# Splitting each Q/K projection into two half-groups over separate pipeline slots, and moving the slots of the next batch's layernorm transposes

A Trainium2 kernel in raw Bass, reviewed for correctness before it was run.

## The reference

~~~python
import numpy as np
import jax
import jax.numpy as jnp
def _softmax(x, axis=-1):
    return jax.nn.softmax(x, axis=axis)
def _gelu(x):
    return jax.nn.gelu(x, approximate=True)
def _silu(x):
    return jax.nn.silu(x)
def _sigmoid(x):
    return jax.nn.sigmoid(x)
def _layernorm(x, axis=-1, eps=1e-5):
    m = jnp.mean(x, axis=axis, keepdims=True)
    v = jnp.var(x, axis=axis, keepdims=True)
    return (x - m) / jnp.sqrt(v + eps)
def _scatter_add(tgt, idx, src, axis=0):
    return tgt.at[idx].add(src)
def _segment_sum(src, seg, n):
    return jax.ops.segment_sum(src, seg, n)
kernel_name = 'mk_adj_preln_d1_adj_512_c73bf2'
def setup_inputs(seed: int = 0):
    np.random.seed(seed)
    _w = jnp.asarray
    def _rec_inputs():
        import jax
        import jax.numpy as jnp
        _gk = jax.random.key(seed)
        x = -0.0002928 + 1 * jax.random.normal(jax.random.fold_in(_gk, 1), (16, 1024, 512), jnp.float32)
        _w = (1.0 + jnp.arange(1024, dtype=jnp.float32)) ** -0.5
        _w = _w / _w.mean()
        _pij = jnp.clip(0.0078125 * _w[:, None] * _w[None, :], 0.0, 1.0)
        _a = jax.random.uniform(jax.random.fold_in(_gk, 2), (1024, 1024)) < _pij
        _a = jnp.logical_or(_a, jnp.eye(1024, dtype=bool))
        _af = _a.astype(jnp.float32)
        adj = _af
        return x, adj
    x, adj = _rec_inputs()
    def _L0_gnn_setup():
        import jax, jax.numpy as jnp
        import numpy as np
        B, N, D = (4, 2048, 512)
        H, HD = (8, 64)
        key = jax.random.key(seed)
        ks = jax.random.split(key, 6)
        x = jax.random.normal(ks[0], (B, N, D), dtype=jnp.float32)
        adj = (jax.random.uniform(ks[1], (N, N)) < 0.1).astype(jnp.float32)
        adj = jnp.maximum(adj, jnp.eye(N, dtype=jnp.float32))
        s = 0.02
        Wq = jax.random.normal(ks[2], (D, H * HD), dtype=jnp.float32) * s
        Wk = jax.random.normal(ks[3], (D, H * HD), dtype=jnp.float32) * s
        Wv = jax.random.normal(ks[4], (D, H * HD), dtype=jnp.float32) * s
        bq = jnp.zeros((H * HD,), dtype=jnp.float32)
        bk = jnp.zeros((H * HD,), dtype=jnp.float32)
        bv = jnp.zeros((H * HD,), dtype=jnp.float32)
        return {'x': x, 'adj': adj, 'Wq': Wq, 'bq': bq, 'Wk': Wk, 'bk': bk, 'Wv': Wv, 'bv': bv}
    _L0_gnn_all = _L0_gnn_setup()
    _L0_gnn_in = {k: v for k, v in _L0_gnn_all.items() if k in ('Wq', 'bq', 'Wk', 'bk', 'Wv', 'bv', )}
    del _L0_gnn_all
    return {
        "x": x,
        "adj": adj,
        "L0_gnn_Wq": _L0_gnn_in["Wq"],
        "L0_gnn_bq": _L0_gnn_in["bq"],
        "L0_gnn_Wk": _L0_gnn_in["Wk"],
        "L0_gnn_bk": _L0_gnn_in["bk"],
        "L0_gnn_Wv": _L0_gnn_in["Wv"],
        "L0_gnn_bv": _L0_gnn_in["bv"],
    }
def reference(x, adj, L0_gnn_Wq, L0_gnn_bq, L0_gnn_Wk, L0_gnn_bk, L0_gnn_Wv, L0_gnn_bv):
    import jax
    import jax.numpy as jnp
    def _L0_gnn_ref(x, adj, Wq, bq, Wk, bk, Wv, bv):
        import jax, jax.numpy as jnp
        import numpy as np
        B, N, D = (4, 2048, 512)
        H, HD = (8, 64)
        b, n, _ = x.shape
        q = (x @ Wq + bq).reshape(b, n, H, HD)
        k = (x @ Wk + bk).reshape(b, n, H, HD)
        v = (x @ Wv + bv).reshape(b, n, H, HD)
        scores = jnp.einsum('bihd,bjhd->bhij', q, k) / jnp.sqrt(jnp.float32(HD))
        mask = jnp.where(adj == 0, jnp.float32(-1000000000.0), jnp.float32(0.0))
        scores = scores + mask[None, None, :, :]
        weights = jax.nn.softmax(scores, axis=-1)
        out = jnp.einsum('bhij,bjhd->bihd', weights, v)
        return out.reshape(b, n, H * HD)
    h = jnp.maximum(_layernorm(x, axis=-1), 0.0)
    x = x + _L0_gnn_ref(h, adj, L0_gnn_Wq, L0_gnn_bq, L0_gnn_Wk, L0_gnn_bk, L0_gnn_Wv, L0_gnn_bv)
    return x
_drawn_inputs = setup_inputs
def setup_inputs(seed=0):
    import zlib
    import numpy as np
    out = dict(_drawn_inputs(seed))
    spreads = {'L0_gnn_bq': (0.0, 0.8), 'L0_gnn_bk': (0.0, 0.8), 'L0_gnn_bv': (0.0, 0.1)}
    factors = {'L0_gnn_Wq': 7.476, 'L0_gnn_Wk': 6.99}
    for name, (base, spread) in spreads.items():
        noise = np.random.default_rng([zlib.crc32(name.encode()), seed]).standard_normal(out[name].shape)
        drawn = base * np.exp(spread * noise) if base else spread * noise
        out[name] = jnp.asarray(drawn.astype(out[name].dtype))
    for name, factor in factors.items():
        out[name] = (out[name] * factor).astype(out[name].dtype)
    return out
~~~

## The kernel before

This version passed the check below.

~~~python
from contextlib import ExitStack
import numpy as np
import concourse.bass as bass
from concourse import mybir
F32 = mybir.dt.float32
F32R = mybir.dt.float32r
BF16 = mybir.dt.bfloat16
ALU = mybir.AluOpType
ACT = mybir.ActivationFunctionType
AX = mybir.AxisListType
P = 128
B, N, D, H = 16, 1024, 512, 8
HD = D // H
C = D // P
NB = N // P
PAIRS = H // 2
GROUPS = 2 * H
GB = NB // 2
UNITS = GROUPS * NB
SBLOCKS = H * NB
SCALE = float(HD) ** -0.5
EPS = 1e-5
MASKED = 1.0e9
HALF = N // 2
RING = 8
LEAD = 5
LAG = 2
QK_AT = {32 * p + s: (p, k) for p in range(PAIRS) for k, s in enumerate((5, 9, 13, 17))}
HT_SLOTS = (83, 86, 88, 92, 96, 99, 103, 107)
HT_AT = {s: t for t, s in enumerate(HT_SLOTS)}
STATS_AT = {s - 4: t for t, s in enumerate(HT_SLOTS)}
V_FROM = UNITS - 6
V_AT = {V_FROM + j: (1, j) for j in range(6)} | {0: (0, 6), 1: (0, 7)}
V_SPLIT_AT = {s + 1: v for s, v in V_AT.items() if s + 1 < UNITS} | {0: (0, 5)}
XLN = 3
XLN_USES = [len(range(r, NB, XLN)) for r in range(XLN)]
def some(n):
    return not (isinstance(n, int) and n <= 0)
def adj_preln_kernel(nc, x, adj, Wq, bq, Wk, bk, Wv, bv, out):
    with ExitStack() as ctx:
        def sb(name, shape, dt=F32):
            return ctx.enter_context(nc.sbuf_tensor(name, shape, dt))
        def sem(name):
            return ctx.enter_context(nc.semaphore(name))
        wqk_dram = nc.dram_tensor("wqk_split", [PAIRS, P, 2 * C * 2 * P], F32, kind="Internal").ap()
        probs = sb("probs", [P, RING, N])
        mask = sb("mask", [P, NB, N], BF16)
        hT = sb("hT", [P, 2, C, N], F32R)
        vs = sb("vs", [P, NB, H, 2 * HD], F32R)
        qA = sb("qA", [P, N], F32R)
        k1A = sb("k1A", [P, N], F32R)
        k2A = sb("k2A", [P, N], F32R)
        qB = sb("qB", [P, 2, N], F32R)
        k1B = sb("k1B", [P, 2, N], F32R)
        k2B = sb("k2B", [P, 2, N], F32R)
        wv = sb("wv", [P, 2, C, D], F32R)
        wqk = sb("wqk", [P, 2, C, 2, P], F32R)
        pT = sb("pT", [P, 2, 2, GB * P], F32R)
        oT = sb("oT", [P, GB * P])
        xres = sb("xres", [P, 2, NB, P])
        xln = sb("xln", [P, XLN, D])
        proj = sb("proj", [P, HALF])
        vb = sb("vb", [P, D])
        bv_all = sb("bv_all", [P, D])
        bqk = sb("bqk", [P, 2, PAIRS])
        ident = sb("ident", [P, P])
        yparts = sb("yparts", [P, GB, 2, HD])
        y = sb("y", [P, GB, HD])
        negmax = sb("negmax", [P, RING])
        rowsum = sb("rowsum", [P, 2 * RING])
        rinv = sb("rinv", [P, 2, GB])
        bn = sb("bn", [P, XLN, nc.vector.BN_STATS_DIM])
        mv = sb("mv", [P, XLN, 2])
        rstd = sb("rstd", [P, XLN])
        negmean = sb("negmean", [P, XLN])
        minus_half = sb("minus_half", [P, 1])
        stage = probs[:, 0:6, :].rearrange("p a n -> p (a n)").rearrange(
            "p (w c n) -> p w c n", w=3, c=C)
        wqk_stage = vs[:, :, :, :].rearrange("p a h d -> p (a h d)").rearrange(
            "p (r w c l n) -> p r w c l n", r=PAIRS, w=2, c=C, l=2)
        S = ctx.enter_context(nc.psum_tensor("S", [P, 2, N], F32))
        T = ctx.enter_context(nc.psum_tensor("T", [P, 2, GB * P], F32))
        O = ctx.enter_context(nc.psum_tensor("O", [P, GB * P], F32))
        misc = ctx.enter_context(nc.psum_tensor("misc", [P, D], F32))
        w_in, adj_in, b_in = sem("w_in"), sem("adj_in"), sem("b_in")
        wv_split, wqk_split, wqk_stored = sem("wv_split"), sem("wqk_split"), sem("wqk_stored")
        w_hi, w_used = sem("w_hi"), sem("w_used")
        mask_made, mask_zero, consts, ident_zero = sem("mask_made"), sem("mask_zero"), sem("consts"), sem("ident_zero")
        bias_made = sem("bias_made")
        wqk_in = sem("wqk_in")
        xln_in = [sem(f"xln_in{r}") for r in range(XLN)]
        xres_in = [sem(f"xres_in{r}") for r in range(2)]
        stored = [sem(f"stored{r}") for r in range(2)]
        bn_done, mv_done, ln_part, ln_done = sem("bn_done"), sem("mv_done"), sem("ln_part"), sem("ln_done")
        h_turned, h_hi, h_lo = sem("h_turned"), sem("h_hi"), sem("h_lo")
        qk_mm, qk_evac, qk_ready = sem("qk_mm"), sem("qk_evac"), sem("qk_ready")
        qk_high, k_own, k_natural = sem("qk_high"), sem("k_own"), sem("k_natural")
        v_mm, v_biased, v_hi, v_ready = sem("v_mm"), sem("v_biased"), sem("v_hi"), sem("v_ready")
        scored, shifted, exped = sem("scored"), sem("shifted"), sem("exped")
        turned, p_hi, p_lo, contracted = sem("turned"), sem("p_hi"), sem("p_lo"), sem("contracted")
        inverted, y_copied = sem("inverted"), sem("y_copied")
        o_copied, o_turned, y_summed, y_scaled, y_added = (
            sem("o_copied"), sem("o_turned"), sem("y_summed"), sem("y_scaled"), sem("y_added"))
        dve_passed, gp_passed, sp_passed = sem("dve_passed"), sem("gp_passed"), sem("sp_passed")
        block = ctx.enter_context(nc.Block())
        def qk_buffers(pair, second):
            if not second:
                return qA[:, :], k1A[:, :], k2A[:, :]
            r = pair % 2
            return qB[:, r, :], k1B[:, r, :], k2B[:, r, :]
        def before(b, slot, is_y, last):
            uses = []
            for s in range(slot + 1):
                if s in V_AT and not (last and s >= V_FROM):
                    nxt, j = V_AT[s]
                    uses.append((s, False, v_biased, NB * (b + nxt) + j + 1))
                if s in QK_AT and not (last and QK_AT[s][0] == PAIRS - 1):
                    p, k = QK_AT[s]
                    uses.append((s, False, qk_evac, 4 * (PAIRS * b + p + 1) + k + 1))
                if s in HT_AT and not last:
                    uses.append((s, False, h_lo, NB * (b + 1) + HT_AT[s] + 1))
                if s % NB == LAG:
                    uses.append((s, True, y_copied, GROUPS * b + s // NB))
            at = [n for n, use in enumerate(uses) if use[:2] == (slot, is_y)][0]
            if at == 0:
                return v_biased, NB * b + 6
            return uses[at - 1][2:]
        @block.sync
        def _(sp):
            def load_xln(b, t):
                sp.sem_inc(sp_passed)
                sp.dma_start(xln[:, t % XLN, :], x[b, t * P:(t + 1) * P, :]).then_inc(xln_in[t % XLN], 16)
            def load_xres(b, p):
                sp.sem_inc(sp_passed)
                src = x[b].rearrange("(i t) c -> t i c", t=P)[:, :, p * P:(p + 1) * P]
                sp.dma_start(xres[:, p % 2], src).then_inc(xres_in[p % 2], 16)
            def load_wqk(p):
                sp.dma_start(wqk[:].rearrange("p w c l n -> p (w c l n)").bitcast(F32),
                             wqk_dram[p]).then_inc(wqk_in, 16)
            def store(b, p):
                sp.sem_inc(sp_passed)
                dst = out[b].rearrange("(i t) c -> t i c", t=P)[:, :, p * P:(p + 1) * P]
                sp.dma_start(dst, xres[:, p % 2]).then_inc(stored[p % 2], 16)
            for t in range(XLN):
                sp.dma_start(xln[:, t, :], x[0, t * P:(t + 1) * P, :]).then_inc(xln_in[t], 16)
            for w, src in enumerate((Wq, Wk, Wv)):
                sp.dma_start(stage[:, w], src.rearrange("(c p) n -> p c n", p=P)).then_inc(w_in, 16)
            for w, src in enumerate((bq, bk)):
                sp.dma_start(bqk[:, w, :], src.rearrange("(r p) -> p r", p=P),
                             allow_slow_non_contiguous=True).then_inc(b_in, 16)
            sp.dma_start(bv_all[:], bv.partition_broadcast(P)).then_inc(b_in, 16)
            sp.wait_ge(wqk_split, 4)
            sp.dma_start(wqk_dram.rearrange("r p n -> p r n"),
                         wqk_stage.rearrange("p r w c l n -> p r (w c l n)").bitcast(F32)).then_inc(wqk_stored, 16)
            sp.wait_ge(w_used, 1)
            sp.dma_start(probs[:, :, :], adj.rearrange("(i p) n -> p i n", p=P)).then_inc(adj_in, 16)
            sp.wait_ge(wqk_stored, 16)
            load_wqk(0)
            for t in range(XLN, NB):
                sp.wait_ge(h_turned, t - XLN + 1)
                load_xln(0, t)
            for p in range(2):
                load_xres(0, p)
            sp.wait_ge(qk_mm, 4)
            load_wqk(1)
            def body(b, first=False, last=False):
                for p in range(PAIRS):
                    if not (first and p == 0):
                        sp.wait_ge(y_added, 4 * (PAIRS * b + p))
                        if p == 0:
                            store(b - 1, PAIRS - 1)
                        else:
                            store(b, p - 1)
                        if not (last and p == PAIRS - 1):
                            r = (p + 1) % 2
                            sp.wait_ge(stored[r], 16 * (2 * b + (p + 1) // 2))
                            if p == PAIRS - 1:
                                load_xres(b + 1, 0)
                            else:
                                load_xres(b, p + 1)
                    if not (last and p >= PAIRS - 2):
                        sp.wait_ge(qk_mm, 4 * (PAIRS * b + p + 1) + 4)
                        load_wqk((p + 2) % PAIRS)
                    if last:
                        continue
                    if p == 1:
                        sp.wait_ge(h_turned, NB * (b + 1))
                        for t in range(XLN):
                            load_xln(b + 1, t)
                    if p == 2:
                        for t in range(XLN, NB):
                            sp.wait_ge(h_turned, NB * (b + 1) + t - XLN + 1)
                            load_xln(b + 1, t)
            body(0, first=True)
            with sp.Fori(1, B - 1) as b:
                body(b)
            body(B - 1, last=True)
            sp.wait_ge(y_added, GROUPS * B)
            store(B - 1, PAIRS - 1)
            for r in range(2):
                sp.wait_ge(stored[r], 16 * B * PAIRS // 2)
        @block.gpsimd
        def _(gp):
            gp.memset(ident[:], 0.0).then_inc(ident_zero, 1)
            gp.memset(minus_half[:], -0.5).then_inc(ident_zero, 1)
            gp.wait_ge(ident_zero, 2)
            gp.affine_select(out=ident[:], in_=ident[:], compare_op=ALU.not_equal, fill=1.0, base=0,
                             pattern=[[-1, P]], channel_multiplier=1).then_inc(consts, 1)
            def normalise(b, t):
                r, n = t % XLN, NB * b + t
                gp.wait_ge(mv_done, n + 1)
                gp.sem_inc(gp_passed)
                gp.tensor_scalar(rstd[:, r:r + 1], mv[:, r, 1:2], EPS, None, ALU.add).then_inc(ln_part, 1)
                gp.tensor_scalar(negmean[:, r:r + 1], mv[:, r, 0:1], -1.0, None, ALU.mult).then_inc(ln_part, 1)
                gp.wait_ge(ln_part, 3 * n + 2)
                gp.tensor_tensor(rstd[:, r:r + 1], rstd[:, r:r + 1], minus_half[:], ALU.pow).then_inc(ln_part, 1)
                gp.wait_ge(ln_part, 3 * n + 3)
                gp.sem_inc(gp_passed)
                gp.tensor_scalar(xln[:, r, :], xln[:, r, :], negmean[:, r:r + 1], rstd[:, r:r + 1],
                                 ALU.add, ALU.mult).then_inc(ln_done, 1)
            def split_v(b, j):
                gp.wait_ge(v_hi, NB * b + j + 1)
                v3 = vs[:, j, :, :].bitcast(F32)
                gp.tensor_tensor(vs[:, j, :, HD:], vb[:].rearrange("p (h d) -> p h d", h=H),
                                 v3[:, :, :HD], ALU.subtract).then_inc(v_ready, 1)
            def k_low(b, p, k):
                n = 4 * (PAIRS * b + p) + k
                cols = slice(k // 2 * HALF, (k // 2 + 1) * HALF)
                gp.wait_ge(k_own, n + 2)
                for second in range(2):
                    _, k1, k2 = qk_buffers(p, second)
                    rows = slice(HD * second, HD * second + HD)
                    gp.tensor_tensor(k2[rows, cols], proj[rows, :], k1[rows, cols].bitcast(F32),
                                     ALU.subtract).then_inc(k_natural, 1)
                    gp.wait_ge(k_natural, n + 1 + second)
                gp.sem_inc(gp_passed)
            def finish(b, g):
                n, p = GROUPS * b + g, (g // 4) % 2
                if some(n):
                    gp.wait_ge(y_added, n)
                gp.wait_ge(y_copied, n + 1)
                gp.tensor_tensor(y[:], yparts[:, :, 0], yparts[:, :, 1], ALU.add).then_inc(y_summed, 1)
                gp.wait_ge(inverted, n + 1)
                gp.wait_ge(y_summed, n + 1)
                gp.tensor_tensor(y[:], y[:], rinv[:, g % 2, :].unsqueeze(2).to_broadcast([P, GB, HD]),
                                 ALU.mult).then_inc(y_scaled, 1)
                gp.wait_ge(y_scaled, n + 1)
                if g % 4 == 0:
                    gp.wait_ge(xres_in[p], 16 * (2 * b + (g // 8) + 1))
                cols = HD * ((g // 2) % 2)
                dst = xres[:, p, GB * (g % 2):GB * (g % 2) + GB, cols:cols + HD]
                gp.tensor_tensor(dst, dst, y[:], ALU.add).then_inc(y_added, 1)
            for t in range(NB):
                normalise(0, t)
            for k in (0, 2):
                k_low(0, 0, k)
            for j in range(5):
                split_v(0, j)
            def body(b, first=False, last=False):
                for u in range(UNITS):
                    if u in STATS_AT and not last:
                        normalise(b + 1, STATS_AT[u])
                    if u in V_SPLIT_AT and not (last and u > V_FROM):
                        nxt, j = V_SPLIT_AT[u]
                        split_v(b + nxt, j)
                    if u - 1 in QK_AT and QK_AT[u - 1][1] % 2 == 0 and not (
                            last and QK_AT[u - 1][0] == PAIRS - 1):
                        k_low(b, QK_AT[u - 1][0] + 1, QK_AT[u - 1][1])
                    if u % NB == LAG and not (first and u == LAG):
                        if u == LAG:
                            finish(b - 1, GROUPS - 1)
                        else:
                            finish(b, u // NB - 1)
            body(0, first=True)
            with gp.Fori(1, B - 1) as b:
                body(b)
            body(B - 1, last=True)
            finish(B - 1, GROUPS - 1)
        @block.tensor
        def _(pe):
            def turn_h(b, t, free=None):
                pe.wait_ge(ln_done, NB * b + t + 1)
                if free:
                    pe.wait_ge(*free)
                for c in range(C):
                    mm = pe.transpose(misc[:, c * P:(c + 1) * P], xln[:, t % XLN, c * P:(c + 1) * P], ident[:])
                mm.then_inc(h_turned, 1)
            def project_qk(b, p, k, free):
                w, half = 1 - k % 2, k // 2
                pair = PAIRS * b + p
                cols = slice(half * HALF, (half + 1) * HALF)
                pe.wait_ge(h_lo, NB * (b + p // PAIRS) + GB * (half + 1))
                pe.wait_ge(wqk_in, 16 * (pair + 1))
                pe.wait_ge(*free)
                parts = [(c, wl, hl) for c in range(C) for wl, hl in ((0, 0), (0, 1), (1, 0))]
                for n, (c, wl, hl) in enumerate(parts):
                    mm = pe.matmul(misc[:], wqk[:, w, c, wl, :], hT[:, hl, c, cols],
                                   start=n == 0, stop=n == len(parts) - 1)
                mm.then_inc(qk_mm, 1)
            def project_v(b, j, free):
                pe.wait_ge(h_lo, NB * (b + 1))
                pe.wait_ge(*free)
                if isinstance(b, int) and b == 0:
                    pe.wait_ge(wv_split, 1)
                parts = [(c, wl, hl) for c in range(C) for wl, hl in ((0, 0), (1, 0), (0, 1))]
                for n, (c, wl, hl) in enumerate(parts):
                    mm = pe.matmul(misc[:], hT[:, hl, c, j * P:(j + 1) * P], wv[:, wl, c, :],
                                   start=n == 0, stop=n == len(parts) - 1)
                mm.then_inc(v_mm, 1)
            def score(b, s):
                n = SBLOCKS * b + s
                q, k1, k2 = qk_buffers(s // 16, (s // 8) % 2)
                i = s % NB
                pe.wait_ge(qk_ready, 4 * (PAIRS * b + s // 16 + 1))
                if some(n - 1):
                    pe.wait_ge(exped, n - 1)
                for half in range(2):
                    cols = slice(half * HALF, (half + 1) * HALF)
                    dst = S[:, s % 2, cols]
                    pe.matmul(dst, q[:, i * P:(i + 1) * P], k1[:, cols], start=True, stop=False)
                    mm = pe.matmul(dst, q[:, i * P:(i + 1) * P], k2[:, cols], start=False, stop=True)
                mm.then_inc(scored, 1)
            def turn_probs(b, u):
                n, g, j = UNITS * b + u, u // NB, u % NB
                if j == 0:
                    pe.wait_ge(exped, GB * (GROUPS * b + g + 1))
                if some(n - 1):
                    pe.wait_ge(p_lo, n - 1)
                for i in range(GB):
                    mm = pe.transpose(T[:, u % 2, i * P:(i + 1) * P],
                                      probs[:, (GB * g + i) % RING, j * P:(j + 1) * P], ident[:])
                mm.then_inc(turned, 1)
            def contract(b, u):
                n, g, j, head = UNITS * b + u, u // NB, u % NB, u // (2 * NB)
                if g == 0:
                    pe.wait_ge(v_ready, NB * b + j + 1)
                if j == 0 and some(GROUPS * b + g):
                    pe.wait_ge(o_copied, GROUPS * b + g)
                pe.wait_ge(p_lo, n + 1)
                for part in range(2):
                    mm = pe.matmul(O[:], vs[:, j, head, :], pT[:, u % 2, part, :],
                                   start=(j == 0 and part == 0), stop=(j == NB - 1 and part == 1))
                mm.then_inc(contracted, 1)
            def turn_out(b, g, free):
                pe.wait_ge(o_copied, GROUPS * b + g + 1)
                pe.wait_ge(*free)
                for i in range(GB):
                    mm = pe.transpose(misc[:, i * P:(i + 1) * P], oT[:, i * P:(i + 1) * P], ident[:])
                mm.then_inc(o_turned, 1)
            def score_ahead(b, u, last):
                s = u // 2 + LEAD
                if u % 2 == 0 and s < SBLOCKS:
                    score(b, s)
                if u % 2 == 0 and s >= SBLOCKS and not last:
                    score(b + 1, s - SBLOCKS)
            def fill(b, u, last):
                if u in V_AT and not (last and u >= V_FROM):
                    nxt, j = V_AT[u]
                    project_v(b + nxt, j, before(b, u, False, last))
                if u in QK_AT and not (last and QK_AT[u][0] == PAIRS - 1):
                    p, k = QK_AT[u]
                    project_qk(b, p + 1, k, before(b, u, False, last))
                if u in HT_AT and not last:
                    turn_h(b + 1, HT_AT[u], before(b, u, False, last))
            pe.wait_ge(consts, 1)
            for t in range(NB):
                turn_h(0, t, (h_lo, t) if t else None)
            for k in range(4):
                project_qk(0, 0, k, (qk_evac, k) if k else (h_lo, NB))
            for s in range(LEAD):
                score(0, s)
            for j in range(6):
                project_v(0, j, (v_biased, j) if j else (qk_evac, 4))
            def body(b, first=False, last=False):
                for u in range(UNITS):
                    if u % NB == LAG:
                        fill(b, u, last)
                        turn_probs(b, u)
                        score_ahead(b, u, last)
                        contract(b, u - LAG)
                        if u == LAG and not first:
                            turn_out(b - 1, GROUPS - 1, before(b, u, True, last))
                        if u > LAG:
                            turn_out(b, u // NB - 1, before(b, u, True, last))
                        continue
                    if u >= LAG:
                        contract(b, u - LAG)
                    elif not first:
                        contract(b - 1, UNITS - LAG + u)
                    turn_probs(b, u)
                    score_ahead(b, u, last)
                    fill(b, u, last)
            body(0, first=True)
            with pe.Fori(1, B - 1) as b:
                body(b)
            body(B - 1, last=True)
            for u in range(UNITS - LAG, UNITS):
                contract(B - 1, u)
            turn_out(B - 1, GROUPS - 1, (y_copied, GROUPS * B - 1))
        @block.scalar
        def _(act):
            def copy_out(b, g):
                n = GROUPS * b + g
                act.wait_ge(contracted, NB * (n + 1))
                if some(n):
                    act.wait_ge(o_turned, n)
                act.copy(oT[:], O[:]).then_inc(o_copied, 1)
            def copy_y(b, g):
                n = GROUPS * b + g
                act.wait_ge(o_turned, n + 1)
                if some(n):
                    act.wait_ge(y_summed, n)
                act.copy(yparts[:].rearrange("p i l d -> p (i l d)"), misc[:]).then_inc(y_copied, 1)
            def probs_hi(b, u):
                n = UNITS * b + u
                act.wait_ge(turned, n + 1)
                if some(n - 1):
                    act.wait_ge(contracted, n - 1)
                act.copy(pT[:, u % 2, 0, :], T[:, u % 2, :]).then_inc(p_hi, 1)
            def exponential(b, s):
                n = SBLOCKS * b + s
                free = NB * (GROUPS * b + s // GB - 1)
                if some(free):
                    act.wait_ge(turned, free)
                act.wait_ge(shifted, n + 1)
                act.activation(probs[:, s % RING, :], S[:, s % 2, :], ACT.Exp,
                               bias=negmax[:, s % RING:s % RING + 1], scale=-1.0,
                               accum_out=rowsum[:, s % (2 * RING):s % (2 * RING) + 1]).then_inc(exped, 1)
            def evacuate_qk(b, p, k):
                w, pair = 1 - k % 2, PAIRS * b + p
                act.wait_ge(qk_mm, 4 * pair + k + 1)
                if some(4 * pair + k):
                    act.wait_ge(qk_ready, 4 * pair + k)
                if k % 2:
                    act.wait_ge(k_natural, 4 * pair + k + 1)
                act.activation(proj[:], misc[:], ACT.Identity, bias=bqk[:, w, p % PAIRS:p % PAIRS + 1],
                               scale=-SCALE if w == 0 else 1.0).then_inc(qk_evac, 1)
            def high(b, p, k, second):
                cols = slice(k // 2 * HALF, (k // 2 + 1) * HALF)
                q, k1, _ = qk_buffers(p, second)
                at = HD if second else 0
                if not second:
                    act.wait_ge(qk_evac, 4 * (PAIRS * b + p) + k + 1)
                if k % 2:
                    act.copy(q[at:at + HD, cols], proj[at:at + HD, :]).then_inc(qk_high, 1)
                else:
                    act.copy(k1[HD - at:2 * HD - at, cols], proj[at:at + HD, :]).then_inc(qk_high, 1)
            def h_high(b, t):
                act.wait_ge(h_turned, NB * b + t + 1)
                act.activation(hT[:, 0, :, t * P:(t + 1) * P], misc[:].rearrange("p (c n) -> p c n", c=C),
                               ACT.Relu).then_inc(h_hi, 1)
            def v_high(b, j):
                act.wait_ge(v_biased, NB * b + j + 1)
                used = UNITS * (b - 1) + UNITS - NB + j + 1
                if some(used):
                    act.wait_ge(contracted, used)
                act.copy(vs[:, j, :, :HD], vb[:].rearrange("p (h d) -> p h d", h=H)).then_inc(v_hi, 1)
            act.wait_ge(bias_made, 1)
            for t in range(NB):
                h_high(0, t)
            for k in range(4):
                evacuate_qk(0, 0, k)
                high(0, 0, k, 0)
                high(0, 0, k, 1)
            for s in range(LEAD - 1):
                exponential(0, s)
            act.wait_ge(wqk_stored, 16)
            for j in range(5):
                v_high(0, j)
            def body(b, first=False, last=False):
                for u in range(UNITS):
                    if u == 1 and not first:
                        copy_out(b - 1, GROUPS - 1)
                    if u > 1 and u % NB == 1:
                        copy_out(b, u // NB - 1)
                    probs_hi(b, u)
                    s = u // 2 + LEAD - 1
                    if u % 2 == 0 and s < SBLOCKS:
                        exponential(b, s)
                    if u % 2 == 0 and s >= SBLOCKS and not last:
                        exponential(b + 1, s - SBLOCKS)
                    if u == LAG and not first:
                        copy_y(b - 1, GROUPS - 1)
                    if u > LAG and u % NB == LAG:
                        copy_y(b, u // NB - 1)
                    if u in V_SPLIT_AT and not (last and u > V_FROM):
                        nxt, j = V_SPLIT_AT[u]
                        v_high(b + nxt, j)
                    if u in QK_AT and not (last and QK_AT[u][0] == PAIRS - 1):
                        evacuate_qk(b, QK_AT[u][0] + 1, QK_AT[u][1])
                    for second in range(2):
                        v = u - second
                        if v in QK_AT and not (last and QK_AT[v][0] == PAIRS - 1):
                            high(b, QK_AT[v][0] + 1, QK_AT[v][1], second)
                    if u in HT_AT and not last:
                        h_high(b + 1, HT_AT[u])
            body(0, first=True)
            with act.Fori(1, B - 1) as b:
                body(b)
            body(B - 1, last=True)
            copy_out(B - 1, GROUPS - 1)
            copy_y(B - 1, GROUPS - 1)
        @block.vector
        def _(dve):
            def stats(b, t):
                r, n = t % XLN, NB * b + t
                dve.wait_ge(xln_in[r], 16 * (XLN_USES[r] * b + t // XLN + 1))
                if some(n - XLN + 1):
                    dve.wait_ge(ln_done, n - XLN + 1)
                dve.bn_stats(bn[:, r, :], xln[:, r, :]).then_inc(bn_done, 1)
                dve.wait_ge(bn_done, n + 1)
                dve.sem_inc(dve_passed)
                dve.bn_aggr(mv[:, r, :], bn[:, r, :]).then_inc(mv_done, 1)
            def h_low(b, t):
                dve.wait_ge(h_hi, NB * b + t + 1)
                cols = slice(t * P, (t + 1) * P)
                dve.scalar_tensor_tensor(hT[:, 1, :, cols], misc[:].rearrange("p (c n) -> p c n", c=C), 0.0,
                                         hT[:, 0, :, cols].bitcast(F32), ALU.max, ALU.subtract).then_inc(h_lo, 1)
            def k_high(b, p, k):
                n = 4 * (PAIRS * b + p) + k
                cols = slice(k // 2 * HALF, (k // 2 + 1) * HALF)
                dve.wait_ge(qk_evac, n + 1)
                for second in range(2):
                    _, k1, _ = qk_buffers(p, second)
                    rows = slice(HD * second, HD * second + HD)
                    dve.tensor_copy(k1[rows, cols], proj[rows, :]).then_inc(k_own, 1)
            def low_across(b, p, k, second):
                n = 4 * (PAIRS * b + p) + k
                cols = slice(k // 2 * HALF, (k // 2 + 1) * HALF)
                q, k1, k2 = qk_buffers(p, second)
                hi, lo = (q, q) if k % 2 else (k1, k2)
                at = HD if second else 0
                if k % 2:
                    dve.wait_ge(qk_high, 2 * n + 1 + second)
                else:
                    dve.wait_ge(k_own, n + 1 + second)
                    if second:
                        dve.wait_ge(qk_high, 2 * n + 2)
                        dve.wait_ge(k_natural, n + 2)
                done = dve.tensor_tensor(lo[HD - at:2 * HD - at, cols], proj[at:at + HD, :],
                                         hi[at:at + HD, cols].bitcast(F32), ALU.subtract)
                if second:
                    done.then_inc(qk_ready, 1)
            def bias_v(b, j):
                n = NB * b + j
                dve.wait_ge(v_mm, n + 1)
                if some(n):
                    dve.wait_ge(v_ready, n)
                dve.tensor_tensor(vb[:], misc[:], bv_all[:], ALU.add).then_inc(v_biased, 1)
            def shift(b, s):
                n = SBLOCKS * b + s
                dve.wait_ge(scored, n + 1)
                dve.sem_inc(dve_passed)
                dve.tensor_tensor_reduce(S[:, s % 2, :], S[:, s % 2, :], mask[:, s % NB, :], 1.0,
                                         3.0e38, ALU.add, ALU.min,
                                         negmax[:, s % RING:s % RING + 1]).then_inc(shifted, 1)
            def probs_low(b, u):
                dve.wait_ge(p_hi, UNITS * b + u + 1)
                dve.tensor_tensor(pT[:, u % 2, 1, :], T[:, u % 2, :], pT[:, u % 2, 0, :].bitcast(F32),
                                  ALU.subtract).then_inc(p_lo, 1)
            def invert(b, g):
                n, r = GROUPS * b + g, g % 2
                if some(n - 1):
                    dve.wait_ge(y_added, n - 1)
                dve.wait_ge(exped, GB * (n + 1))
                at = GB * g % (2 * RING)
                dve.reciprocal(rinv[:, r, :], rowsum[:, at:at + GB]).then_inc(inverted, 1)
            dve.wait_ge(b_in, 48)
            dve.tensor_scalar(bqk[:, 0, :], bqk[:, 0, :], -SCALE, None, ALU.mult).then_inc(bias_made, 1)
            dve.wait_ge(w_in, 48)
            for w in range(2):
                src = stage[:, w].rearrange("p c (r n) -> p c r n", r=PAIRS)
                for r in range(PAIRS):
                    hi = dve.tensor_copy(wqk_stage[:, r, w, :, 0, :], src[:, :, r, :])
                hi.then_inc(w_hi, 1)
            dve.tensor_copy(wv[:, 0], stage[:, 2]).then_inc(w_hi, 1)
            dve.wait_ge(w_hi, 3)
            for w in range(2):
                src = stage[:, w].rearrange("p c (r n) -> p c r n", r=PAIRS)
                for r in range(PAIRS):
                    lo = dve.tensor_tensor(wqk_stage[:, r, w, :, 1, :], src[:, :, r, :],
                                           wqk_stage[:, r, w, :, 0, :].bitcast(F32), ALU.subtract)
                lo.then_inc(wqk_split, 2)
            dve.tensor_tensor(wv[:, 1], stage[:, 2], wv[:, 0].bitcast(F32), ALU.subtract).then_inc(wv_split, 1)
            dve.wait_ge(wv_split, 1)
            dve.sem_inc(w_used, 1)
            for t in range(NB):
                stats(0, t)
                if t >= 1:
                    h_low(0, t - 1)
            h_low(0, NB - 1)
            dve.wait_ge(adj_in, 16)
            for i in range(NB):
                last = dve.tensor_scalar(mask[:, i, :], probs[:, i, :], 0.0, MASKED, ALU.is_equal, ALU.mult)
            last.then_inc(mask_made, 1)
            dve.wait_ge(mask_made, 1)
            for k in range(4):
                if k % 2 == 0:
                    k_high(0, 0, k)
                low_across(0, 0, k, 0)
                low_across(0, 0, k, 1)
            for s in range(LEAD):
                shift(0, s)
            for j in range(6):
                bias_v(0, j)
            def body(b, first=False, last=False):
                for u in range(UNITS):
                    if u == LAG and not first:
                        invert(b - 1, GROUPS - 1)
                    if u > LAG and u % NB == LAG:
                        invert(b, u // NB - 1)
                    v_now = u in V_AT and not (last and u >= V_FROM)
                    if v_now and u % NB == LAG:
                        bias_v(b + V_AT[u][0], V_AT[u][1])
                    probs_low(b, u)
                    s = u // 2 + LEAD
                    if u % 2 == 0 and s < SBLOCKS:
                        shift(b, s)
                    if u % 2 == 0 and s >= SBLOCKS and not last:
                        shift(b + 1, s - SBLOCKS)
                    if v_now and u % NB != LAG:
                        bias_v(b + V_AT[u][0], V_AT[u][1])
                    for ago in range(1, 4):
                        if u - ago in QK_AT and not (last and QK_AT[u - ago][0] == PAIRS - 1):
                            p, k = QK_AT[u - ago]
                            if ago == 1 and k % 2 == 0:
                                k_high(b, p + 1, k)
                            second = ago - 1 if k % 2 else ago - 2
                            if second in (0, 1):
                                low_across(b, p + 1, k, second)
                    if u - 1 in HT_AT and not last:
                        h_low(b + 1, HT_AT[u - 1])
                    if u in STATS_AT and not last:
                        stats(b + 1, STATS_AT[u])
            body(0, first=True)
            with dve.Fori(1, B - 1) as b:
                body(b)
            body(B - 1, last=True)
            invert(B - 1, GROUPS - 1)
_INS = ["x", "adj", "L0_gnn_Wq", "L0_gnn_bq", "L0_gnn_Wk", "L0_gnn_bk", "L0_gnn_Wv", "L0_gnn_bv"]
def kernel(**inputs):
    import concourse.bacc as bacc
    from concourse.bass_utils import run_bass_kernel_spmd
    nc = bacc.Bacc("TRN2", target_bir_lowering=False, num_devices=1)
    arrays, args = {}, []
    for name in _INS:
        a = np.ascontiguousarray(inputs[name])
        arrays[f"in_{name}"] = a
        args.append(nc.dram_tensor(f"in_{name}", a.shape, mybir.dt.from_np(a.dtype), kind="ExternalInput").ap())
    args.append(nc.dram_tensor("out_0", (B, N, D), F32, kind="ExternalOutput").ap())
    adj_preln_kernel(nc, *args)
    r = run_bass_kernel_spmd(nc, [arrays], core_ids=[0])
    return r.results[0]["out_0"]
~~~

## The change

The tensor engine's 12-matmul Q/K projection is a long lump inside one slot of the attention pipeline. The change issues its first six matmuls in a start slot and the last six one or two slots later, so that scores, transposes and contractions run in between and the other engines wait less. The accumulation stays open in the `misc` PSUM bank between the halves, and consumers still key on the end slot through `QK_AT`. The `HT_SLOTS` for the next batch are moved as well; no transpose into `misc` falls inside an open projection.

~~~diff
--- before.py
+++ after.py
@@ -24,10 +24,12 @@
 HALF = N // 2
 RING = 8
 LEAD = 5
 LAG = 2
-QK_AT = {32 * p + s: (p, k) for p in range(PAIRS) for k, s in enumerate((5, 9, 13, 17))}
-HT_SLOTS = (83, 86, 88, 92, 96, 99, 103, 107)
+QK_SLOTS = ((4, 6), (8, 9), (12, 14), (16, 17))
+QK_START = {32 * p + s: (p, k) for p in range(PAIRS) for k, (s, _) in enumerate(QK_SLOTS)}
+QK_AT = {32 * p + s: (p, k) for p in range(PAIRS) for k, (_, s) in enumerate(QK_SLOTS)}
+HT_SLOTS = (83, 84, 86, 88, 92, 94, 96, 103)
 HT_AT = {s: t for t, s in enumerate(HT_SLOTS)}
 STATS_AT = {s - 4: t for t, s in enumerate(HT_SLOTS)}
 V_FROM = UNITS - 6
 V_AT = {V_FROM + j: (1, j) for j in range(6)} | {0: (0, 6), 1: (0, 7)}
@@ -113,10 +115,10 @@
             for s in range(slot + 1):
                 if s in V_AT and not (last and s >= V_FROM):
                     nxt, j = V_AT[s]
                     uses.append((s, False, v_biased, NB * (b + nxt) + j + 1))
-                if s in QK_AT and not (last and QK_AT[s][0] == PAIRS - 1):
-                    p, k = QK_AT[s]
+                if s in QK_START and not (last and QK_START[s][0] == PAIRS - 1):
+                    p, k = QK_START[s]
                     uses.append((s, False, qk_evac, 4 * (PAIRS * b + p + 1) + k + 1))
                 if s in HT_AT and not last:
                     uses.append((s, False, h_lo, NB * (b + 1) + HT_AT[s] + 1))
                 if s % NB == LAG:
@@ -284,20 +286,24 @@
                     pe.wait_ge(*free)
                 for c in range(C):
                     mm = pe.transpose(misc[:, c * P:(c + 1) * P], xln[:, t % XLN, c * P:(c + 1) * P], ident[:])
                 mm.then_inc(h_turned, 1)
-            def project_qk(b, p, k, free):
+            def project_qk(b, p, k, part, free=None):
                 w, half = 1 - k % 2, k // 2
                 pair = PAIRS * b + p
                 cols = slice(half * HALF, (half + 1) * HALF)
-                pe.wait_ge(h_lo, NB * (b + p // PAIRS) + GB * (half + 1))
-                pe.wait_ge(wqk_in, 16 * (pair + 1))
-                pe.wait_ge(*free)
+                if part == 0:
+                    pe.wait_ge(h_lo, NB * (b + p // PAIRS) + GB * (half + 1))
+                    pe.wait_ge(wqk_in, 16 * (pair + 1))
+                    pe.wait_ge(*free)
                 parts = [(c, wl, hl) for c in range(C) for wl, hl in ((0, 0), (0, 1), (1, 0))]
-                for n, (c, wl, hl) in enumerate(parts):
+                count = len(parts) // 2
+                for n in range(part * count, (part + 1) * count):
+                    c, wl, hl = parts[n]
                     mm = pe.matmul(misc[:], wqk[:, w, c, wl, :], hT[:, hl, c, cols],
                                    start=n == 0, stop=n == len(parts) - 1)
-                mm.then_inc(qk_mm, 1)
+                if part == 1:
+                    mm.then_inc(qk_mm, 1)
             def project_v(b, j, free):
                 pe.wait_ge(h_lo, NB * (b + 1))
                 pe.wait_ge(*free)
                 if isinstance(b, int) and b == 0:
@@ -356,18 +362,22 @@
             def fill(b, u, last):
                 if u in V_AT and not (last and u >= V_FROM):
                     nxt, j = V_AT[u]
                     project_v(b + nxt, j, before(b, u, False, last))
+                if u in QK_START and not (last and QK_START[u][0] == PAIRS - 1):
+                    p, k = QK_START[u]
+                    project_qk(b, p + 1, k, 0, before(b, u, False, last))
                 if u in QK_AT and not (last and QK_AT[u][0] == PAIRS - 1):
                     p, k = QK_AT[u]
-                    project_qk(b, p + 1, k, before(b, u, False, last))
+                    project_qk(b, p + 1, k, 1)
                 if u in HT_AT and not last:
                     turn_h(b + 1, HT_AT[u], before(b, u, False, last))
             pe.wait_ge(consts, 1)
             for t in range(NB):
                 turn_h(0, t, (h_lo, t) if t else None)
             for k in range(4):
-                project_qk(0, 0, k, (qk_evac, k) if k else (h_lo, NB))
+                project_qk(0, 0, k, 0, (qk_evac, k) if k else (h_lo, NB))
+                project_qk(0, 0, k, 1)
             for s in range(LEAD):
                 score(0, s)
             for j in range(6):
                 project_v(0, j, (v_biased, j) if j else (qk_evac, 4))
~~~

## The check

The check is the build for the chip, then a run in the instruction-level simulator with its race detector on. The run must end, and the outputs must be finite and agree with the reference within bounds. The ways it can end:

A. it passes
B. a data race: two accesses to the same memory (SBUF, PSUM or DRAM) that nothing orders, a PSUM bank conflict among them
C. a semaphore race: a wait that different increments can meet, or an increment or clear that is not ordered with a wait and can change what the wait sees
D. deadlock or hang: instructions wait on each other for ever, whether the build finds the cycle, the simulator stops, or the run times out
E. NaN or inf turns up in an output or on the way
F. wrong values: finite, but they differ from the reference by more than the check allows
G. a read of memory that was never written or still holds another tile's data, or an access out of bounds
H. the build refuses the kernel: no space, an operand or instruction that the hardware rules do not allow, or a check of the builder such as low-precision accumulation
I. the chip stops the program with an error

## The review, before the run

**Open accumulation in `misc`.** This is the largest risk. Any use of the bank between the halves would clear written-bits or overwrite the sum.
- The open intervals, modulo 32, are 4–6, 8–9, 12–14 and 16–17.
- `turn_out` runs at u%8==2, so at 2, 10, 18, 26 and so on; none falls inside an interval.
- V uses 122–127, 0 and 1.
- The new HT slots are 83, 84, 86, 88, 92, 94, 96 and 103. The intervals near them are 80–81, 100–102 and 104–105, so 103 sits between two groups.
- `S`, `T`, `O` and `misc` take 4+2+1+1 banks, so matmuls issued between the halves touch other banks. `O` already accumulates across slots in the same way.
- `start=n == 0` and `stop=n == len(parts) - 1` use the global index, so there is one start and one stop per group, in the old order.

**Hand-over of `misc`.** `before` now lists projections by `QK_START`, and the next user waits on that projection's `qk_evac`. That signal follows `qk_mm`, which only part 1 raises. Samples:
- slot 10 waits `qk_evac` 4(4b+1)+2;
- slot 12 waits `y_copied` 16b+1;
- slot 103 waits `qk_evac` 4(4b+4)+1;
- slot 104 waits `h_lo` 8(b+1)+8.

**Least trusted place: batch 0, slot 4.** The list holds a `y` use at slot 2 that batch 0 does not run, so the free wait is `y_copied` ≥ 0 and orders nothing. The real previous reader is `bias_v(0, 7)` on the vector engine in slot 1.
- With the old start at slot 5, PE had waited `p_lo` ≥ 4. That also led back through `v_high(0, 7)` on ACT.
- At slot 4 the wait is `p_lo` ≥ 3, raised by `probs_low(2)`, whose `p_hi` comes before `v_high(0, 7)`. The ACT path is gone.
- `probs_low(2)` still follows `bias_v(0, 7)` in vector program order, and its increment fires on completion. The kernel already relies on this: the first `low_across` reads `proj` with no increment and is covered by the second's `qk_ready`. The pair is ordered.

**Q/K buffers.** The last score on `qA/k1A/k2A` for pair p is s=16p+7, at slot 32p+4. `score_ahead` precedes `fill` there. Writers wait on `qk_evac`, hence on `qk_mm` at slot 32p+6, so no reader is overtaken. The next reader at 32p+22 waits `qk_ready`.

**`proj` with the tighter 6→9 gap.** `low_across(k=0, second=1)` now runs in DVE slot 9, the slot where ACT evacuates k=1 and waits for it. DVE needs only `probs_hi(9)`, which ACT issues earlier in the slot, `qk_high` from ACT slot 7, and `k_natural` from GpSimd slot 7. There is no cycle. The 14→17 pair is the same.

**Layernorm ring of three.** Stats slots are 79, 80, 82, 84, 88, 90, 92 and 99.
- Tile t's load needs turn t−3. The pairs are 83<84, 84<88, 86<90, 88<92 and 92<99.
- The tightest is stats 3 at DVE slot 84. SP needs `qk_mm` 16b+16 (slot 81) and the turn at 83, and that turn needs only `ln_done` for tile 0 and `y_copied` 16b+10. It stalls for a DMA but cannot deadlock.
- `turn_h(1)` at PE slot 84 waits `h_lo` of tile 0. DVE issues that in slot 84 before stats 3, after PE's own `turn_probs` and `score`.
- GpSimd slot 79 runs `normalise` before `k_low`, while DVE issues `k_high` before stats. Slot 90 runs `normalise` before `finish(b, 10)`, which nothing in that slot's chain needs. Neither closes a cycle.

**`hT` and `wqk`.** The last projection reading the old batch ends at slot 81, before the turn at 83. Slot 100 needs four tiles (turned by 88) and slot 108 needs eight (turned by 103). `wqk` reloads wait for four `qk_mm`, so never between halves.

**Counts, bounds, numerics.** `qk_mm` still rises by four per pair. The prologue calls both halves back to back. The last batch skips the p = 3 entries of both dictionaries. Shapes, dtypes and summation order are unchanged.

Chances: A 89%, B 4%, C 1%, D 3%, E 0.5%, F 1.5%, G 0.5%, H 0.4%, I 0.1%.

Forecast: A

## The result

The version passed the check.

## Which parts matter

Each of these was run through the same check:

- the change without its part at lines 117 to 118 (from `if s in QK_AT and not (last and QK_AT[s][0] == PAIRS - 1):`) of the kernel before: was refused by the build ("IndexError: list index out of range /   line 403, in _: body(0, first=True) /   line 402, in body: fill(b, u, last)")

## Why

The passing run covers the whole change. One further run restores one part of the kernel before. The rest is counted from the code.

**The open sum in `misc`.** Each Q/K group now starts at slot 4, 8, 12 or 16 modulo 32 and ends at 6, 9, 14 or 17.
- `turn_out` runs at u%8 == 2, so 10 lies between groups and 18 lies after them.
- V uses 122–127, 0 and 1.
- The layernorm transposes use 83, 84, 86, 88, 92, 94, 96 and 103; 103 falls between the groups 100–102 and 104–105.
- Matmuls issued between the halves write `S`, `T` or `O`, which lie in other banks.

If a user of `misc` did fall inside a group, `before` would hand it that group's `qk_evac`. With an end at 19, for example, `turn_out` at 18 would stand ahead of part 1 in PE order and wait for an evacuation that needs part 1's `qk_mm`. That would hang (not run).

**One start and one stop per group.** The loop `for n in range(part * count, (part + 1) * count)` keeps the global index, so `start=n == 0` is true only in part 0. A local index would set start again in part 1, which on the chip would drop the first six products (not run).

**The hand-over table.** `fill` passes `before` the start slot, so `before` must list that slot. The run with the old `QK_AT` lines in `before` decides this: it was refused with "IndexError: list index out of range", reached from `fill` in `body(0, first=True)`. At slot 4 of batch 0 that list holds slots 0, 1 and the y use of 2, with no `(4, False)`. The start and end tables share no slot, so this mismatch stops the build at the first split group of the body.

**Signals only at the end.** `if part == 1:` guards `qk_mm`, so it still rises four per pair. ACT evacuates finished sums, and `load_wqk` overwrites the single `wqk` buffer only after all four groups. An increment in both parts would let evacuation and reload start early (not run).

**Slot 4 of batch 0.** The free wait is `y_copied` ≥ 0 and orders nothing. The previous reader is `bias_v(0, 7)` in vector slot 1. PE has already waited `p_lo` ≥ 3, and the third increment comes from `probs_low(2)`, later in vector order. The race detector reported nothing.

**`proj` with the 6→9 and 14→17 gaps.** The second half of `low_across` for an even k falls in the vector slot where ACT evacuates the next k. ACT issues `probs_hi` for that slot before the evacuation, so the vector engine can get past `probs_low`.

**Ring of three layernorm tiles.** Stats of tile 3 at 84 follow the turn of tile 0 at 83. Later pairs are 84 before 88, 86 before 90, 88 before 92 and 92 before 99.

**Not settled.** No run keeps the old `HT_SLOTS`. Modulo 32 the dropped slots 99 and 107 are 3 and 11, also outside every group, so the count does not show that the move is needed for correctness. No timing is shown, so any gain in speed is open.

## On a chip

The simulator pass does not show that the slot 4 hand-over of batch 0 holds in silicon: there the matmul's first write to `misc` follows the vector read only through vector program order and a later instruction's increment. The Trainium skill's VectorE page measures that consecutive vector instructions with no semaphore between them do not make a read-after-write safe; it does not measure this case of an earlier read followed by a later completion, so the code and that page leave it open. No chip run and no timing is shown.

## The review in hindsight

The forecast was right. The deciding step was listing the open intervals modulo 32 and placing every other user of `misc` against them, with `before` checked at sample slots. Working out that batch 0's slot 4 wait is `y_copied` ≥ 0, and then finding the vector-order path through `probs_low(2)`, settled, for this check, the place most likely to race.

One statement is inexact. "Any use of the bank between the halves would clear written-bits or overwrite the sum" passes over the wait that `before` supplies. Every in-body user of `misc` takes its wait for the bank from that table, so a misplaced user would wait for `qk_evac` of the unfinished group and PE would block itself. The likely failure there is a hang, not wrong values.

The review also did not say that a slot which `fill` asks for and `before` does not list stops the build. The indexing `[0]` in `before` shows it, and the run with the old lines confirmed it.

## What to carry to other kernels

When one accumulation group is split over several pipeline slots, list every other user of that PSUM bank against the open intervals, and check that start and stop still come once per group. Where its consumers count one increment per group, as those of `qk_mm` do, raise the completion signal no earlier than the last matmul of the last piece, since evacuation and buffer reloads count on it. Where a helper derives waits from a schedule table, key it on the slot where the bank is first taken, and keep it in step with the code that issues the work. The run with the old lines restored failed at the build on that mismatch.
